# A change to a kernel

A Trainium2 kernel in raw Bass. Each change is traced through the code before it is run; then its result is given, and at the end why.

## The inputs

From the reference program:

~~~python
kernel_name = 'mk_perceiver_d2_seqx_r8_9d4441'
~~~

The reference program's inputs, by name, type and shape:

~~~text
x: float32 [128, 32, 128]
ctx_1024: float32 [128, 257, 128]
L0_xattn_Wk: float32 [128, 128]
L0_xattn_Wv: float32 [128, 128]
L0_xattn_bv: float32 [128]
L0_xattn_Wq: float32 [128, 128]
L0_xattn_bq: float32 [128]
L0_xattn_Wo: float32 [128, 128]
L0_xattn_bo: float32 [128]
L0_attn_Wq: float32 [128, 128]
L0_attn_bq: float32 [128]
L0_attn_Wk: float32 [128, 128]
L0_attn_bk: float32 [128]
L0_attn_Wv: float32 [128, 128]
L0_attn_bv: float32 [128]
L0_attn_Wpos: float32 [128, 128]
L0_attn_Wf: float32 [128, 128]
L0_attn_bf: float32 [128]
L0_attn_u: float32 [16, 8]
L0_attn_v: float32 [16, 8]
L0_attn_gamma: float32 [128]
L0_attn_beta: float32 [128]
L0_ffn_Wg: float32 [128, 8]
L0_ffn_alpha: float32 [8]
L0_ffn_ln_w: float32 [8, 128]
L0_ffn_ln_b: float32 [8, 128]
L0_ffn_fc1_w: float32 [8, 128, 512]
L0_ffn_fc1_b: float32 [8, 512]
L0_ffn_fc2_w: float32 [8, 512, 128]
L0_ffn_fc2_b: float32 [8, 128]
L1_xattn_Wq: float32 [128, 128]
L1_xattn_Wk: float32 [128, 128]
L1_xattn_Wv: float32 [128, 128]
L1_xattn_Wo: float32 [128, 128]
L1_xattn_bo: float32 [128]
L1_attn_w_q: float32 [128, 128]
L1_attn_w_k: float32 [128, 32]
L1_attn_w_v: float32 [128, 32]
L1_attn_w_o: float32 [128, 128]
L1_attn_norm_w: float32 [128]
L1_ffn_router_w: float32 [8, 128]
L1_ffn_w1: float32 [8, 128, 512]
L1_ffn_w2: float32 [8, 512, 128]
~~~

## The kernel

This version passes the check below. Parts that the changes do not touch are left out, as marked.

~~~python
from contextlib import ExitStack
import numpy as np
import concourse.bass as bass
from concourse import mybir
from concourse.alu_op_type import AluOpType as ALU
F32 = mybir.dt.float32
I32 = mybir.dt.int32
U32 = mybir.dt.uint32
ACT = mybir.ActivationFunctionType
AX = mybir.AxisListType
DS = bass.ds
P = 128
D = 128
SEQS, LEN = 128, 32
CTX = 257
B4 = P // LEN
TILES = SEQS // B4
HALF = TILES // 2
H, HD = 16, 8
G, H4 = 4, 4
KC = 96
KEYS = 3 * KC
E, F, FC = 8, 512, 4
TOPK = 2
# ... lines 25 to 27 left out
WIDTH = D + 1
# ... lines 29 to 34 left out
C_ID, C_M16, C_M4G, C_M4P, C_R4 = 0, 128, 144, 148, 152
C_CAUSAL, C_ROPE, C_PE, C_IOTA = 184, 216, 248, 280
C_TRI, C_ONES = 288, 416
C_JOB, C_BASE = 544, 544 + JOBS
# ... lines 39 to 45 stand in the diff
    c[:, C_ID:C_ID + P] = np.eye(P)
    c[p, C_M16 + p // HD] = 1.0
    c[p, C_M4G + (p // HD) % H4] = 1.0
# ... lines 49 to 62 left out
    c[:, C_PE:C_PE + LEN] = pe.T
    c[:, C_IOTA:C_IOTA + E] = np.arange(E)
    c[:, C_TRI:C_TRI + P] = (p[:, None] < p[None, :])
    c[:, C_ONES:C_ONES + P] = 1.0
    c[:, C_JOB:C_JOB + JOBS] = np.arange(JOBS) * P
# ... lines 68 to 73 stand in the diff
    c[:, C_RMS:C_RMS + 2] = 1.0 + RMS_EPS, RMS_EPS * LN_EPS
    return c
class Tile:
    def __init__(self, step, p, stage, halves=HALF, unroll=2):
        self.half, self.par, self.unroll = step + (p - stage) // unroll, (p - stage) % unroll, unroll
        self.two = self.par % 2
        self.known = isinstance(step, int)
        self.live = not self.known or 0 <= self.half < halves
# ... lines 82 to 84 left out
    def cols(self, width=P):
        return DS(self.n * width, width) if not self.known else slice(self.n * width, (self.n + 1) * width)
    def nth(self, each=1):
        return (self.n + 1) * each
    def nth_of_pair(self, each=1):
        return (self.half + 1) * each
    def past(self, back=1):
        return not self.known or self.n >= back
    def unit(self, u, back=0, each=16):
        return self.n * each + u + 1 - back
    def past_unit(self, u, back, each=16):
        return not self.known or self.n * each + u >= back
    def before(self, back=1, each=1):
        return (self.n + 1 - back) * each
def over_tiles(eng, stages, work, halves=HALF, unroll=2):
    if unroll > 2:
        halves = halves * 2 // unroll
# ... lines 102 to 112 left out
class Tail:
# ... lines 114 to 116 left out
        self.x_new = m.sem(name + "_x_new")
# ... lines 118 to 120 left out
        self.pool_step = m.sem(name + "_norm_step")
        self.steps = 1 + 3 * len(forms)
# ... lines 123 to 158 left out
    def pool(self, pool, t):
        m, nc = self.m, self.m.nc
        pool.wait_ge(self.mv_ready, t.nth())
        step = t.before(1, self.steps)
        if t.past():
            pool.wait_ge(self.pool_step, step)
        mv = self.mv[:, t.par, :]
        for out, a, b in self.forms:
            r = self.rstd[:, 0:1]
            for n, (dst, x, y, op) in enumerate(((r, mv[:, 1:2], a, ALU.mult), (r, r, b, ALU.add),
                                                 (out[:, t.cols(1)], r, C_POW, ALU.pow))):
                nc.gpsimd.tensor_tensor(dst, x, m.const[:, y:y + 1], op).then_inc(self.pool_step, 1)
                step = step + 1
                pool.wait_ge(self.pool_step, step)
        nc.gpsimd.tensor_tensor(m.MEAN[:, t.cols(1)], mv[:, 0:1], m.const[:, C_ONES:C_ONES + 1],
                                ALU.mult).then_inc(self.pool_step, 1)
def normed(m, out, t, factor):
    return m.nc.vector.tensor_scalar(out, m.X[:, t.cols()], m.MEAN[:, t.cols(1)], factor[:, t.cols(1)],
                                     ALU.subtract, ALU.mult)
class Chip:
    pass
def sinks(m, which):
    return {"z": (m.RZ, C_Z, C_Z + 1), "ln": (m.RN, C_LN, C_LN + 1), "rms": (m.RN, C_RMS, C_RMS + 1)}[which]
def setup_pass(m):
    nc = m.nc
    loaded = m.sem("weights_loaded")
    x_in = [m.sem("x_in_a"), m.sem("x_in_b")]
# ... lines 186 to 191 stand in the diff
    ones_row = c[0:1, C_ONES:C_ONES + P]
    ws = m.w
    with nc.Block() as block:
        @block.sync
        def _(sp):
            for n in range(2):
                sp.dma_start(m.X[:, n * 2048:(n + 1) * 2048].rearrange("p (t d) -> p t d", d=D),
# ... lines 199 to 204 stand in the diff
            mm = nc.tensor.matmul
            one = dict(start=True, stop=True)
            mm(m.ps[0][:, 0:D], ws["Wq0"][:, :], ws["Wk0"][:, :], **one)
            mm(m.ps[0][:, D:D + 1], ws["Wk0"][:, :], m.cols[:, m.c_bq0:m.c_bq0 + 1], **one)
            mm(m.ps[1][:, 0:D], ws["Wv0"][:, :], ws["Wo0T"][:, :], **one).then_inc(folded, 1)
            bias = [("bv0", "Wo0T", 0), ("bv_a", "Wf", 1), (None, None, 2)]
            for n, (vec, wt, row) in enumerate(bias):
                dst = m.ps[2 + n][:, 0:D]
                if vec:
                    k = m.colidx[vec]
# ... lines 215 to 225 stand in the diff
            nc.vector.tensor_scalar(m.c0[:, :], m.ps[0][:, D:D + 1], s0, None, ALU.mult).then_inc(evac, 1)
            nc.vector.tensor_copy(m.N0[:, :], m.ps[1][:, 0:D]).then_inc(evac, 1)
            for n, dst in enumerate((m.b0, m.bA, m.bX)):
                nc.vector.tensor_copy(dst[:, :], m.ps[2 + n][:, 0:D]).then_inc(evac, 1)
            nc.vector.tensor_tensor(
                m.ptab[:, :, 1:1 + LEN],
                m.ps[5][:, 0:LEN].unsqueeze(1).broadcast_to([P, H, LEN]),
                c[:, C_M16:C_M16 + H].unsqueeze(2).broadcast_to([P, H, LEN]), ALU.mult).then_inc(evac, 1)
            for k, (a, b) in enumerate(((m.colidx["bq_a"], m.colidx["u"]), (m.colidx["bq_a"], m.colidx["v"]))):
                nc.vector.tensor_tensor(m.bqu[:, k:k + 1], m.cols[:, a:a + 1], m.cols[:, b:b + 1],
                                        ALU.add).then_inc(evac, 1)
# ... lines 237 to 240 left out
def cross_one_head(m):
    nc = m.nc
    ctx_in = [m.sem("p1_ctx_in_a"), m.sem("p1_ctx_in_b")]
    rows_in = [m.sem("p1_rows_in_a"), m.sem("p1_rows_in_b")]
# ... lines 245 to 248 left out
    tail = Tail(m, "p1", [sinks(m, "ln")])
    ident = m.const[:, C_ID:C_ID + P]
    ps = m.ps
    s0 = float(D) ** -0.5
    with ExitStack() as own, nc.Block() as block:
        sb = lambda n, shape: own.enter_context(nc.sbuf_tensor("p1_" + n, shape, F32))
        ctxT = sb("ctxT", [P, 2, B4, CTX])
        ctxN = sb("ctxN", [KC, 2, B4, 3, D])
        z, o, zT, qT, oT = sb("z", [P, 2, D]), sb("o", [P, 2, D]), sb("zT", [P, 2, P]), sb("qT", [P, 2, P]), sb("oT", [P, 2, P])
        prob = sb("prob", [P, 2, KEYS])
        pT = sb("pT", [KC, 2, 3, P])
        xb = sb("xb", [P, 2, D])
        z2, z2T = sb("z2", [P, 2, D]), sb("z2T", [P, 2, P])
        nmax, total, recip = sb("nmax", [P, 2]), sb("total", [P, 4]), sb("recip", [P, 2])
# ... lines 263 to 315 left out
                    nc.tensor.matmul(ps[7][:, 0:D], oT[:, t.par, :], m.N0[:, :], start=True, stop=True).then_inc(s["y_ps"], 1)
# ... lines 317 to 321 left out
                    nc.tensor.matmul(ps[2][:, 0:P], m.M0[:, :], zT[:, t.par, :], start=True, stop=True).then_inc(s["q_ps"], 1)
# ... lines 323 to 337 left out
                    nc.tensor.transpose(ps[0][:, 0:P], z[:, t.par, :], ident).then_inc(s["zT_ps"], 1)
# ... lines 339 to 455 left out
                    nc.gpsimd.tensor_tensor(xb[:, t.par, :], m.X[:, t.cols()], m.b0[:, :], ALU.add).then_inc(s["xb"], 1)
# ... lines 457 to 461 left out
    nc, ps = m.nc, m.ps
    done, moved, stored = m.sem("p3_done"), m.sem("p3_moved"), [m.sem(f"p3_stored{n}") for n in range(4)]
    moved_a = m.sem("p3_moved_a")
    with ExitStack() as own, nc.Block() as block:
        rows = own.enter_context(nc.sbuf_tensor("p3_rows", [P, 4, H * LEN], F32))
# ... lines 467 to 499 left out
def self_attention(m, name, relative):
    nc, ps, c = m.nc, m.ps, m.const
# ... lines 502 to 506 left out
    tail = Tail(m, name, [sinks(m, "z")] + ([sinks(m, "ln")] if relative else []))
    ident = c[:, C_ID:C_ID + P]
    col = lambda n: m.cols[:, m.colidx[n]:m.colidx[n] + 1]
    scale = float(D if relative else HD) ** -0.5
# ... lines 511 to 513 left out
    with ExitStack() as own, nc.Block() as block:
        sb = lambda n, shape: own.enter_context(nc.sbuf_tensor(name + "_" + n, shape, F32))
        z, qT, kT = (sb(n, [P, 2, P]) for n in ("z", "qT", "kT"))
# ... lines 517 to 520 left out
        score, prob = sb("score", [P, 2, H * LEN]), sb("prob", [P, 2, H * LEN])
        mx, recip = sb("mx", [P, 2, H]), sb("recip", [P, 2, H])
        pT = sb("pT", [P, 2, G, P])
        o, oT, xb, zres = (sb(n, [P, 2, P]) for n in ("o", "oT", "xb", "zres"))
# ... lines 525 to 610 left out
                    nc.tensor.matmul(ps[7][:, 0:D], oT[:, t.par, :], wo, start=True, stop=True).then_inc(s["y_ps"], 1)
# ... lines 612 to 616 left out
                    nc.tensor.transpose(ps[0][:, 0:P], z[:, t.par, :], ident).then_inc(s["zT_ps"], 1)
# ... lines 618 to 772 left out
        def _(pool):
            def work(at):
# ... lines 775 to 785 left out
                if t.live:
                    pool.wait_ge(s["maxed"], t.nth())
                    sc = by_head(score[:, t.par, :])
                    nc.gpsimd.tensor_tensor(sc, sc, mx[:, t.par, :].unsqueeze(2).broadcast_to([P, H, LEN]),
                                            ALU.subtract).then_inc(s["shifted"], 1)
# ... lines 791 to 794 left out
                if t.live:
                    if t.past(2):
                        pool.wait_ge(tail.x_new, t.before(2))
# ... lines 798 to 802 left out
                    nc.gpsimd.tensor_tensor(xb[:, t.par, :], m.X[:, t.cols()], more, ALU.add).then_inc(s["xb"], 1)
# ... lines 804 to 806 left out
def causal_attention(m):
# ... lines 808 to 840 stand in the diff
                t = at(0)
                if t.live:
                    if t.past(2):
                        sp.wait_ge(joined.x_new, t.before(2))
                    sp.dma_start(y[:, t.par, :], results[t.cols(), :]).then_inc(y_in[t.par], 16)
                t = at(2)
                if t.live:
                    if t.past(2):
# ... lines 849 to 1090 stand in the diff
        return w.transpose(1, 0, 2).reshape(D, E * F)
    def second(w):
        return w.reshape(E, FC, P, D).transpose(2, 0, 1, 3).reshape(P, E * FC * D)
    return {
        "Wg": f["L0_ffn_Wg"], "router_T": f["L1_ffn_router_w"].T,
        "w1_0": first(f["L0_ffn_fc1_w"]), "w2_0": second(f["L0_ffn_fc2_w"]),
# ... lines 1097 to 1099 left out
        "b2": np.tile(f["L0_ffn_fc2_b"].reshape(1, E * D), (P, 1)), "alpha": np.tile(f["L0_ffn_alpha"][None], (P, 1)),
    }
def route(m, name, layer):
    nc, ps, c = m.nc, m.ps, m.const
    s = {n: m.sem(name + "_" + n) for n in (
        "loaded", "z", "zT_ps", "zT", "logit_ps", "logits", "best", "which", "whichf", "hot", "both", "gap", "cum", "rank_ps",
        "ranked", "prod", "slotf", "slot", "dest", "pad", "x", "go", "count_ps", "step", "exp", "mapped", "gaps")}
    SETS = 4
    scattered = [m.sem(name + f"_scattered{n}") for n in range(SETS)]
    ident = c[:, C_ID:C_ID + P]
    tri, ones = c[:, C_TRI:C_TRI + P], c[:, C_ONES:C_ONES + P]
# ... lines 1111 to 1114 left out
    with ExitStack() as own, nc.Block() as block:
        sb = lambda n, shape, dt=F32: own.enter_context(nc.sbuf_tensor(name + "_" + n, shape, dt))
        z, zT, x = sb("z", [P, 2, P]), sb("zT", [P, 2, P]), sb("x", [P, SETS, TOPK, WIDTH])
# ... lines 1118 to 1121 left out
        cum, both = sb("cum", [P, 2, E]), sb("both", [P, 2, E])
# ... lines 1123 to 1129 left out
        full, before = sb("full", [P, E, TILES]), sb("before", [P, E, E])
# ... lines 1131 to 1156 left out
                    nc.tensor.transpose(ps[t.two][:, 0:P], z[:, t.two, :], ident).then_inc(s["zT_ps"], 1)
# ... lines 1158 to 1266 left out
                    nc.vector.tensor_tensor(both[:, t.two, :], h[:, 0:E], h[:, E:2 * E], ALU.add).then_inc(s["both"], 1)
# ... lines 1268 to 1343 left out
def experts(m, name, layer):
    nc, ps = m.nc, m.ps
    s = {n: m.sem(name + "_" + n) for n in ("xT_ps", "xT", "w", "h_ps", "h", "aT", "y_ps", "y", "dest", "go")}
    SETS = 8
# ... lines 1348 to 1352 left out
    ident = m.const[:, C_ID:C_ID + P]
    biased = layer == 0
    with ExitStack() as own, nc.Block() as block:
        sb = lambda n, shape: own.enter_context(nc.sbuf_tensor(name + "_" + n, shape, F32))
# ... lines 1357 to 1482 left out
def combine(m, name):
# ... lines 1484 to 1487 left out
    x_new, stored = m.sem(name + "_x_new"), m.sem(name + "_stored")
# ... lines 1489 to 1528 left out
def build(nc, a, out, upto=99):
    m = Chip()
    m.nc = nc
    with ExitStack() as ctx:
        in_use = []
        def sem(name):
            in_use.append(nc.alloc_semaphore(name=name))
            return in_use[-1]
        def end_pass():
            nc.clear_and_free_semaphores(in_use)
            in_use.clear()
# ... lines 1540 to 1546 stand in the diff
        m.bnst, m.mv, m.rstd = sb("bnst", [P, 2, 6]), sb("mv", [P, 2, 2]), sb("rstd", [P, 4])
        m.mv_all, m.factor = sb("mv_all", [P, 2 * TILES]), sb("factor", [P, TILES])
# ... lines 1549 to 1557 left out
        m.bias = sb("bias", [P, E * F])
        m.a = a
        m.bqu = sb("bqu", [P, 2])
        m.cols, m.rows = sb("cols", [P, len(COLS)]), sb("rows", [1, 3 * D])
# ... lines 1562 to 1564 left out
        m.setup_loads = [(m.const[:, :], a["const"]), (m.cols[:, :], a["cols"]), (m.rows[:, :], a["rows"])]
        m.setup_loads += [(m.w[n][:, :], a[n]) for n in WEIGHTS]
        m.x_dram = a["x"].rearrange("(t b) i d -> t (b i) d", b=B4)
        m.ctxT_dram, m.ctxN_dram = a["ctxT"], a["ctxN"]
# ... lines 1569 to 1574 stand in the diff
        for f in passes[:upto]:
            f(m)
            m.end_pass()
# ... lines 1578 to 1584 stand in the diff
    padded = np.concatenate([ctx, np.zeros((SEQS, KEYS - CTX, D), np.float32)], 1)
    a = {
# ... lines 1587 to 1592 stand in the diff
                          f["L0_attn_beta"], f["L1_attn_norm_w"]], 1),
        "rows": np.concatenate([f["L0_xattn_bo"], f["L0_attn_bf"], f["L1_xattn_bo"]])[None],
        "Wq0": f["L0_xattn_Wq"], "Wk0": f["L0_xattn_Wk"], "Wv0": f["L0_xattn_Wv"], "Wo0T": f["L0_xattn_Wo"].T,
        "Wq_a": f["L0_attn_Wq"], "Wk_a": f["L0_attn_Wk"], "Wv_a": f["L0_attn_Wv"], "Wpos": f["L0_attn_Wpos"],
        "Wf": f["L0_attn_Wf"],
        "WqT_x": f["L1_xattn_Wq"].T, "WkT_x": f["L1_xattn_Wk"].T, "WvT_x": f["L1_xattn_Wv"].T,
        "WoT_x": f["L1_xattn_Wo"].T,
        "w_q": f["L1_attn_w_q"], "w_k": np.tile(f["L1_attn_w_k"], (1, G)),
        "w_v": np.tile(f["L1_attn_w_v"], (1, G)), "w_o": f["L1_attn_w_o"],
# ... lines 1602 to 1614 left out
~~~

## The check

Each version is built for the chip and then run in the instruction-level simulator with its race detector on. The run must end, and the outputs must be finite and agree with the reference within bounds. A version can fail by a data race, a semaphore race, a deadlock, NaN or inf, wrong values, a read of memory that it has not written, or a refusal by the build. The simulator fills memory that was never written with NaN and refuses most reads of bytes that still belong to an earlier tile.

## Change 1, to the kernel above

~~~diff
--- before.py
+++ after.py
@@ -39,7 +39,8 @@
 C_DEST, C_PAD = C_BASE + E, C_BASE + E + TOPK * TILES
 C_POW = C_PAD + PADS
 C_Z, C_LN, C_RMS = C_POW + 1, C_POW + 3, C_POW + 5
-C_ALL = C_POW + 7
+C_SECOND = C_POW + 7
+C_ALL = C_SECOND + P
 def shape_constants():
     c = np.zeros((P, C_ALL), np.float32)
     p = np.arange(P)
@@ -68,6 +69,7 @@
     c[:, C_BASE:C_BASE + E] = np.arange(E) * REGION
     c[:, C_DEST:C_DEST + TOPK * TILES] = TOPK * p[:, None] + [TOPK * P * t + k for t in range(TILES) for k in range(TOPK)]
     c[:, C_PAD:C_PAD + PADS] = TOPK * TOKENS + P * np.arange(PADS) + p[:, None]
+    c[:, C_SECOND:C_SECOND + P] = (p % 32 == 1)[:, None]
     c[:, C_POW] = -0.5
     c[:, C_Z:C_Z + 2] = 1.0, LN_EPS
     c[:, C_LN:C_LN + 2] = 1.0 + LN_EPS, LN_EPS * LN_EPS
@@ -186,6 +188,7 @@
     folded = m.sem("folded")
     evac = m.sem("fold_evacuated")
     zeroed = m.sem("setup_zeroed")
+    last_done, last_stored = m.sem("setup_last_values"), m.sem("setup_last_stored")
     tail = Tail(m, "setup", [sinks(m, "z")])
     loads = m.setup_loads
     c = m.const
@@ -199,6 +202,9 @@
                              m.x_dram[n * 16:(n + 1) * 16].rearrange("t p d -> p t d")).then_inc(x_in[n], 16)
             for dst, src in loads:
                 sp.dma_start(dst, src).then_inc(loaded, 16)
+            sp.wait_ge(last_done, 1)
+            sp.dma_start(m.vl_dram[:, :], m.last_values[:, :]).then_inc(last_stored, 16)
+            sp.wait_ge(last_stored, 16)
         @block.tensor
         def _(pe):
             pe.wait_ge(loaded, 16 * len(loads))
@@ -215,11 +221,13 @@
                     mm(dst, m.cols[:, k:k + 1].broadcast_to([D, P]), ws[wt][:, :], start=True, stop=False)
                 mm(dst, ones_row, m.rows[0:1, row * D:(row + 1) * D], start=not vec, stop=True).then_inc(folded, 1)
             mm(m.ps[5][:, 0:LEN], ws["Wpos"][:, :], c[:, C_PE:C_PE + LEN], **one).then_inc(folded, 1)
+            mm(m.ps[6][:, 0:D], ws["ctx_last"][:, :], ws["WvT_x"][:, :], **one).then_inc(folded, 1)
         @block.vector
         def _(dve):
             nc.vector.memset(m.ptab[:, :, :], 0.0).then_inc(zeroed, 1)
             tail.dve_all(dve, x_in)
-            dve.wait_ge(folded, 5)
+            dve.wait_ge(folded, 6)
+            nc.vector.tensor_copy(m.last_values[:, :], m.ps[6][:, 0:D]).then_inc(last_done, 1)
             dve.wait_ge(zeroed, 1)
             s0 = float(D) ** -0.5
             nc.vector.tensor_scalar(m.M0[:, :], m.ps[0][:, 0:D], 1.0, None, ALU.mult).then_inc(evac, 1)
@@ -808,33 +816,38 @@
     self_attention(m, "p8", False)
 def cross_many_heads(m):
     nc, ps, c = m.nc, m.ps, m.const
-    N = B4 * G
-    AHEAD = 4
     LAST = 2 * P
     s = {n: m.sem("p6_" + n) for n in (
-        "z", "zT_ps", "zT", "q_ps", "q", "k_ps", "k", "v_ps", "v", "v_last", "scores", "maxed", "probs", "recip",
-        "normed", "pT_ps", "pT", "last_ps", "last", "o_ps", "masked", "oT", "y_ps", "xb")}
+        "z", "zT_ps", "zT", "q_ps", "q", "k_ps", "k", "v_ps", "v", "scores", "last", "maxed", "shifted", "mT_ps", "mT",
+        "p_last", "sT", "probs", "sums_ps", "masked", "halves", "recip", "oT", "y_ps", "xb", "zeroed")}
     ctx_in = [m.sem("p6_ctx_in_a"), m.sem("p6_ctx_in_b")]
+    vl_in = [m.sem("p6_vl_in_a"), m.sem("p6_vl_in_b")]
     experts_in = m.sem("p6_experts_in")
     y_in, added = [m.sem("p6_y_in_a"), m.sem("p6_y_in_b")], m.sem("p6_added")
     tail = Tail(m, "p6", [sinks(m, "z"), sinks(m, "rms")])
     ident = c[:, C_ID:C_ID + P]
+    ones, second = c[:, C_ONES:C_ONES + P], c[:, C_SECOND:C_SECOND + P]
     s0 = float(D) ** -0.5
+    quad = m.quad[:, :].rearrange("p (g n) -> p g n", g=G)
     with ExitStack() as own, nc.Block() as block:
         sb = lambda n, shape: own.enter_context(nc.sbuf_tensor("p6_" + n, shape, F32))
         ctxT = sb("ctxT", [P, 2, B4, CTX])
         z, zT, oT, xb = (sb(n, [P, 2, P]) for n in ("z", "zT", "oT", "xb"))
         q_all = sb("q_all", [P, 2, B4, H4, LEN])
-        kT = sb("kT", [P, 2, CTX])
-        v, v_last = sb("v", [P, 2, 2, P]), sb("v_last", [G, 2, P])
-        prob = sb("prob", [P, 2, G, CTX])
-        nmax, total, recip = (sb(n, [P, N]) for n in ("nmax", "total", "recip"))
-        pT, p_last = sb("pT", [P, 2, 2, P]), sb("p_last", [G, 2, P])
-        masked = sb("masked", [P, H4, LEN])
+        kT, v, vl = sb("kT", [P, B4, CTX]), sb("v", [P, B4, 2, P]), sb("vl", [P, 2, B4, LEN])
+        nm, nmT, p_last = sb("nm", [P, 2, P]), sb("nmT", [P, 2, P]), sb("p_last", [P, B4, P])
+        pT = sb("pT", [P, 2, G, 2 * P])
+        masked = sb("masked", [P, 2, H4, LEN])
+        halves, recip = sb("halves", [P, 2, LEN]), sb("recip", [P, LEN])
         y = sb("y", [P, 2, TOPK * D])
         joined = Tail(m, "p6_joined", [sinks(m, "z")], (sb("bnst", [P, 2, 6]), sb("mv", [P, 2, 2]), sb("rstd", [P, 4])))
         gates = m.gates[:, :, :].rearrange("p t k -> p (t k)")
         results = m.ys_dram[0:TOPK * TOKENS, :].rearrange("(n k) d -> n (k d)", k=TOPK)
+        last_values = m.vl_dram.rearrange("(t b) (g e) -> g t b e", b=B4, g=G)
+        def seq(t, b, back=0):
+            return t.unit(b, back, B4)
+        def past(t, b, back):
+            return t.past_unit(b, back, B4)
         @block.sync
         def _(sp):
             def work(at):
@@ -849,242 +862,265 @@
                         sp.wait_ge(s["v_ps"], t.before(2, B4))
                     sp.dma_start(ctxT[:, t.par], m.ctxT_dram[:, t.cols(B4 * CTX)].rearrange(
                         "d (b k) -> d b k", k=CTX)).then_inc(ctx_in[t.par], 16)
+                    if t.past(2):
+                        sp.wait_ge(s["sums_ps"], t.before(2, B4))
+                    sp.dma_start(vl[0:P:LEN, t.par], last_values[:, DS(t.n, 1)].rearrange(
+                        "g a b e -> g (a b) e")).then_inc(vl_in[t.par], 16)
             sp.dma_start(m.w1[:, :], m.a["w1_1"]).then_inc(experts_in, 16)
             sp.dma_start(m.w2[:, :], m.a["w2_1"]).then_inc(experts_in, 16)
             over_tiles(sp, 2, work)
             sp.wait_ge(experts_in, 32)
         @block.tensor
         def _(pe):
-            def scores(t, u):
-                b, g = u // G, u % G
+            mm = nc.tensor.matmul
+            def scores(t, b):
                 pe.wait_ge(s["q"], t.nth())
-                pe.wait_ge(s["k"], t.unit(b, 0, B4))
-                if t.past_unit(u, 2):
-                    pe.wait_ge(s["probs"], t.unit(u, 2))
-                rows = slice(32 * g, 32 * g + 32)
-                nc.tensor.matmul(ps[3 + u % 2][:, 0:CTX], q_all[rows, t.par, b], kT[rows, b % 2, :],
-                                 start=True, stop=True, tile_position=(32 * g, 0)).then_inc(s["scores"], 1)
+                pe.wait_ge(s["k"], seq(t, b))
+                if past(t, b, 2):
+                    pe.wait_ge(s["probs"], seq(t, b, 2))
+                for g in range(G):
+                    rows = slice(32 * g, 32 * g + 32)
+                    last = mm(quad[:, g, 0:CTX], q_all[rows, t.par, b], kT[rows, b, :],
+                              start=True, stop=True, tile_position=(32 * g, 0))
+                last.then_inc(s["scores"], 1)
+            def scores_turned(t, b, following):
+                pe.wait_ge(s["mT"], seq(t, b))
+                if following.live:
+                    pe.wait_ge(s["maxed"], seq(t, b, -1))
+                else:
+                    pe.wait_ge(s["probs"], seq(t, b, 1))
+                for n in range(2):
+                    for g in range(G):
+                        rows = slice(32 * g, 32 * g + 32)
+                        mm(quad[:, g, n * P:(n + 1) * P], kT[rows, b, n * P:(n + 1) * P], q_all[rows, t.par, b],
+                           start=True, stop=False, tile_position=(32 * g, 0))
+                    for g in range(G):
+                        two = slice(32 * g, 32 * g + 2)
+                        last = mm(quad[:, g, n * P:(n + 1) * P], second[two, :], nmT[two, b % 2, :],
+                                  start=False, stop=True, tile_position=(32 * g, 0))
+                last.then_inc(s["sT"], 1)
             def keys(t, b):
                 pe.wait_ge(ctx_in[t.par], t.nth_of_pair(16))
-                if t.past_unit(b, 1, B4):
-                    pe.wait_ge(s["k"], t.unit(b, 1, B4))
-                nc.tensor.matmul(ps[1][:, 0:CTX], m.w["WkT_x"][:, :], ctxT[:, t.par, b, :],
-                                 start=True, stop=True).then_inc(s["k_ps"], 1)
+                if past(t, b, 1):
+                    pe.wait_ge(s["k"], seq(t, b, 1))
+                mm(ps[4][:, 0:CTX], m.w["WkT_x"][:, :], ctxT[:, t.par, b, :], start=True, stop=True).then_inc(s["k_ps"], 1)
             def values(t, b):
-                pe.wait_ge(ctx_in[t.par], t.nth_of_pair(16))
-                if t.past_unit(b, 1, B4):
-                    pe.wait_ge(s["v"], t.unit(b, 1, B4))
-                    pe.wait_ge(s["v_last"], t.unit(b, 1, B4))
+                if past(t, b, 1):
+                    pe.wait_ge(s["v"], seq(t, b, 1))
                 for n in range(2):
-                    nc.tensor.matmul(ps[2][:, n * P:(n + 1) * P], ctxT[:, t.par, b, n * P:(n + 1) * P],
-                                     m.w["WvT_x"][:, :], start=True, stop=True)
-                nc.tensor.matmul(ps[2][0:G, LAST:LAST + P], ctxT[:, t.par, b, LAST:LAST + 1].broadcast_to([P, G]),
-                                 m.w["WvT_x"][:, :], start=True, stop=True).then_inc(s["v_ps"], 1)
-            def turn(t, u):
-                b, g = u // G, u % G
-                pe.wait_ge(s["normed"], t.unit(u))
-                bank = ps[5 + u % 2]
-                if t.past_unit(u, 2):
-                    pe.wait_ge(s["pT"], t.unit(u, 2))
-                if u % 2 and t.past_unit(b, 1, B4):
-                    pe.wait_ge(s["last"], t.unit(b, 1, B4))
+                    last = mm(ps[5][:, n * P:(n + 1) * P], ctxT[:, t.par, b, n * P:(n + 1) * P],
+                              m.w["WvT_x"][:, :], start=True, stop=True)
+                last.then_inc(s["v_ps"], 1)
+            def weigh(t, b):
+                pe.wait_ge(s["probs"], seq(t, b))
+                pe.wait_ge(s["v"], seq(t, b))
+                pe.wait_ge(s["p_last"], seq(t, b))
+                pe.wait_ge(vl_in[t.par], t.nth_of_pair(16))
+                if past(t, b, 1):
+                    pe.wait_ge(s["masked"], seq(t, b, 1))
                 for n in range(2):
-                    last = nc.tensor.transpose(bank[:, n * P:(n + 1) * P], prob[:, b % 2, g, n * P:(n + 1) * P], ident)
-                last.then_inc(s["pT_ps"], 1)
-                if g == G - 1:
-                    nc.tensor.transpose(bank[0:G, LAST:LAST + P], prob[:, b % 2, :, LAST], ident).then_inc(s["last_ps"], 1)
-            def weigh(t, u):
-                b, g = u // G, u % G
-                pe.wait_ge(s["pT"], t.unit(u))
-                pe.wait_ge(s["v"], t.unit(b, 0, B4))
-                if g == 0 and t.past_unit(b, 1, B4):
-                    pe.wait_ge(s["masked"], t.unit(b, 1, B4))
+                    for g in range(G):
+                        rows = slice(32 * g, 32 * g + 32)
+                        mm(ps[6][rows, 0:P], v[:, b, n, rows], pT[:, b % 2, g, n * P:(n + 1) * P],
+                           start=(n == 0), stop=False, tile_position=(0, 32 * g), skip_group_check=True)
+                for g in range(G):
+                    rows, one = slice(32 * g, 32 * g + 32), slice(32 * g, 32 * g + 1)
+                    mm(ps[6][rows, 0:P], vl[one, t.par, b, :], p_last[one, b, :],
+                       start=False, stop=True, tile_position=(32 * g, 32 * g), skip_group_check=True)
                 for n in range(2):
-                    nc.tensor.matmul(ps[7][32 * g:32 * g + 32, 0:P], v[:, b % 2, n, 32 * g:32 * g + 32],
-                                     pT[:, u % 2, n, :], start=(n == 0), stop=(n == 1),
-                                     tile_position=(0, 32 * g), skip_group_check=True).then_inc(s["o_ps"], 1)
-                if g == G - 1:
-                    pe.wait_ge(s["last"], t.unit(b, 0, B4))
-                    pe.wait_ge(s["v_last"], t.unit(b, 0, B4))
-                    nc.tensor.matmul(ps[7][:, 0:P], v_last[:, b % 2, :], p_last[:, b % 2, :], start=False, stop=True,
-                                     skip_group_check=True).then_inc(s["o_ps"], 1)
+                    for g in range(G):
+                        rows = slice(32 * g, 32 * g + 32)
+                        mm(ps[6][rows, P:2 * P], ones[:, 0:32], pT[:, b % 2, g, n * P:(n + 1) * P],
+                           start=(n == 0), stop=False, tile_position=(0, 32 * g), skip_group_check=True)
+                for g in range(G):
+                    rows, one = slice(32 * g, 32 * g + 32), slice(32 * g, 32 * g + 1)
+                    last = mm(ps[6][rows, P:2 * P], ones[one, 0:32], p_last[one, b, :],
+                              start=False, stop=True, tile_position=(32 * g, 32 * g), skip_group_check=True)
+                last.then_inc(s["sums_ps"], 1)
+            def turn_max(t, u, b, cur, nxt, prev):
+                pe.wait_ge(s["shifted"], seq(t, u))
+                if b == 1 and nxt.live:
+                    pe.wait_ge(s["zT"], nxt.nth())
+                elif b == 2 and nxt.live:
+                    pe.wait_ge(s["q"], nxt.nth())
+                elif b == 3 and prev.live:
+                    pe.wait_ge(tail.x_new, prev.nth())
+                elif past(t, u, 1):
+                    pe.wait_ge(s["mT"], seq(t, u, 1))
+                nc.tensor.transpose(ps[7][:, 0:P], nm[:, u % 2, :], ident).then_inc(s["mT_ps"], 1)
             def steps(at):
                 cur, nxt, prev = at(3), at(2), at(4)
-                for n in range(N):
-                    t, b = (cur, n // G + 2) if n // G + 2 < B4 else (nxt, n // G + 2 - B4)
-                    if n % G == 1 and t.live:
-                        keys(t, b)
-                    t, u = (cur, n + AHEAD) if n + AHEAD < N else (nxt, n + AHEAD - N)
+                for b in range(B4):
+                    if cur.live:
+                        scores_turned(cur, b, cur if b + 1 < B4 else nxt)
+                    t, u = (cur, b - 1) if b else (prev, B4 - 1)
+                    if t.live:
+                        weigh(t, u)
+                    t, u = (cur, b + 1) if b + 1 < B4 else (nxt, 0)
+                    if t.live:
+                        turn_max(t, u, b, cur, nxt, prev)
+                    t, u = (cur, b + 2) if b + 2 < B4 else (nxt, b + 2 - B4)
                     if t.live:
                         scores(t, u)
-                    t, b = (cur, n // G + 1) if n // G + 1 < B4 else (nxt, 0)
-                    if n % G == 2 and t.live:
-                        values(t, b)
+                    t, u = (cur, b + 3) if b + 3 < B4 else (nxt, b + 3 - B4)
+                    if t.live:
+                        keys(t, u)
                     if cur.live:
-                        turn(cur, n)
-                    t, u = (cur, n - 1) if n else (prev, N - 1)
-                    if t.live:
-                        weigh(t, u)
-                    if n == 3 and prev.live:
-                        pe.wait_ge(s["oT"], prev.nth(B4))
-                        nc.tensor.matmul(ps[0][:, 2 * P:3 * P], oT[:, prev.par, :], m.w["WoT_x"][:, :],
-                                         start=True, stop=True).then_inc(s["y_ps"], 1)
-                    if n == 5 and nxt.live:
+                        values(cur, b)
+                    if b == 0 and nxt.live:
                         pe.wait_ge(s["z"], nxt.nth())
-                        if nxt.past(2):
-                            pe.wait_ge(tail.x_new, nxt.before(2))
-                        nc.tensor.transpose(ps[0][:, 0:P], z[:, nxt.par, :], ident).then_inc(s["zT_ps"], 1)
-                    if n == 7 and nxt.live:
+                        if cur.live:
+                            pe.wait_ge(s["mT"], seq(cur, 1))
+                        nc.tensor.transpose(ps[7][:, P:2 * P], z[:, nxt.par, :], ident).then_inc(s["zT_ps"], 1)
+                    if b == 1 and nxt.live:
                         pe.wait_ge(s["zT"], nxt.nth())
-                        nc.tensor.matmul(ps[0][:, P:2 * P], m.w["WqT_x"][:, :], zT[:, nxt.par, :],
-                                         start=True, stop=True).then_inc(s["q_ps"], 1)
+                        if cur.live:
+                            pe.wait_ge(s["mT"], seq(cur, 2))
+                        mm(ps[7][:, P:2 * P], m.w["WqT_x"][:, :], zT[:, nxt.par, :], start=True, stop=True).then_inc(s["q_ps"], 1)
+                    if b == 2 and prev.live:
+                        pe.wait_ge(s["oT"], seq(prev, B4 - 1))
+                        if cur.live:
+                            pe.wait_ge(s["mT"], seq(cur, 3))
+                        mm(ps[7][:, P:2 * P], oT[:, prev.par, :], m.w["WoT_x"][:, :], start=True, stop=True).then_inc(s["y_ps"], 1)
             over_tiles(pe, 4, steps)
         @block.scalar
         def _(act):
             def steps(at):
                 cur, nxt = at(3), at(2)
-                for n in range(N):
-                    t, u = (cur, n + AHEAD) if n + AHEAD < N else (nxt, n + AHEAD - N)
+                for b in range(B4):
+                    if cur.live:
+                        act.wait_ge(s["sT"], seq(cur, b))
+                        if past(cur, b, 2):
+                            act.wait_ge(s["sums_ps"], seq(cur, b, 2))
+                        nc.scalar.activation(pT[:, b % 2], quad[:, :, 0:2 * P], ACT.Exp).then_inc(s["probs"], 1)
+                    t, u = (cur, b + 1) if b + 1 < B4 else (nxt, 0)
                     if t.live:
-                        act.wait_ge(s["maxed"], t.unit(u))
-                        if t.past_unit(u, 8):
-                            act.wait_ge(s["pT_ps"], t.unit(u, 8))
-                        if u % G == 0 and t.past_unit(u // G, 2, B4):
-                            act.wait_ge(s["last_ps"], t.unit(u // G, 2, B4))
-                        nc.scalar.activation(prob[:, u // G % 2, u % G, :], ps[3 + u % 2][:, 0:CTX], ACT.Exp,
-                                             bias=nmax[:, u:u + 1], accum_out=total[:, u:u + 1]).then_inc(s["probs"], 1)
-                    t, b = (cur, n // G + 2) if n // G + 2 < B4 else (nxt, n // G + 2 - B4)
-                    if n % G == 1 and t.live:
-                        act.wait_ge(s["k_ps"], t.unit(b, 0, B4))
-                        if t.past_unit(b, 2, B4):
-                            act.wait_ge(s["scores"], t.unit(b * G + G - 1, 2 * G))
-                        nc.scalar.activation(kT[:, b % 2, :], ps[1][:, 0:CTX], ACT.Copy).then_inc(s["k"], 1)
-                    t, b = (cur, n // G + 1) if n // G + 1 < B4 else (nxt, 0)
-                    if n % G == 2 and t.live:
-                        act.wait_ge(s["v_ps"], t.unit(b, 0, B4))
-                        act.wait_ge(s["v_last"], t.unit(b, 0, B4))
-                        if t.past_unit(b, 2, B4):
-                            act.wait_ge(s["o_ps"], t.unit(b, 2, B4) * 9)
-                        nc.scalar.activation(v[:, b % 2], ps[2][:, 0:2 * P].rearrange("p (n d) -> p n d", n=2),
+                        act.wait_ge(s["mT"], seq(t, u))
+                        if past(t, u, 4):
+                            act.wait_ge(s["sums_ps"], seq(t, u, 4))
+                        nc.scalar.activation(p_last[:, u, :], nmT[:, u % 2, :], ACT.Exp).then_inc(s["p_last"], 1)
+                    t, u = (cur, b + 3) if b + 3 < B4 else (nxt, b + 3 - B4)
+                    if t.live:
+                        act.wait_ge(s["k_ps"], seq(t, u))
+                        if past(t, u, 4):
+                            act.wait_ge(s["sT"], seq(t, u, 4))
+                        nc.scalar.activation(kT[:, u, :], ps[4][:, 0:CTX], ACT.Copy).then_inc(s["k"], 1)
+                    if cur.live:
+                        act.wait_ge(s["v_ps"], seq(cur, b))
+                        if past(cur, b, 4):
+                            act.wait_ge(s["sums_ps"], seq(cur, b, 4))
+                        nc.scalar.activation(v[:, b], ps[5][:, 0:2 * P].rearrange("p (n d) -> p n d", n=2),
                                              ACT.Copy).then_inc(s["v"], 1)
-                    if n % G == 3 and cur.live:
-                        b = n // G
-                        act.wait_ge(s["last_ps"], cur.unit(b, 0, B4))
-                        act.wait_ge(s["pT"], cur.unit(n))
-                        if cur.past_unit(b, 2, B4):
-                            act.wait_ge(s["o_ps"], cur.unit(b, 2, B4) * 9)
-                        nc.scalar.activation(p_last[:, b % 2, :], ps[6][0:G, LAST:LAST + P], ACT.Copy).then_inc(s["last"], 1)
-                    if n == 5 and nxt.live:
+                    if b == 0 and nxt.live:
                         act.wait_ge(s["zT_ps"], nxt.nth())
                         if nxt.past(2):
                             act.wait_ge(s["q_ps"], nxt.before(2))
-                        nc.scalar.activation(zT[:, nxt.par, :], ps[0][:, 0:P], ACT.Copy, scale=s0).then_inc(s["zT"], 1)
+                        nc.scalar.activation(zT[:, nxt.par, :], ps[7][:, P:2 * P], ACT.Copy, scale=s0).then_inc(s["zT"], 1)
             over_tiles(act, 4, steps)
         def gate(t, k):
             n = t.n * TOPK + k
             return gates[:, n:n + 1] if t.known else gates[:, DS(n, 1)]
         @block.vector
         def _(dve):
+            heads = c[:, C_M4G:C_M4G + H4]
+            def mask(t, b):
+                dve.wait_ge(s["sums_ps"], seq(t, b))
+                if past(t, b, 1):
+                    dve.wait_ge(s["halves"], seq(t, b, 1))
+                nc.vector.tensor_tensor(masked[:, :, :, :], ps[6][:, 0:2 * P].rearrange("p (k h i) -> p k h i", k=2, h=H4),
+                                        heads.unsqueeze(1).unsqueeze(3).broadcast_to([P, 2, H4, LEN]),
+                                        ALU.mult).then_inc(s["masked"], 1)
+            def finish(t, b):
+                dve.wait_ge(s["masked"], seq(t, b))
+                if past(t, b, 1):
+                    dve.wait_ge(s["oT"], seq(t, b, 1))
+                nc.vector.tensor_reduce(halves[:, :, :], masked[:, :, :, :].rearrange("p k h i -> p k i h"), AX.X,
+                                        ALU.add).then_inc(s["halves"], 1)
+                dve.wait_ge(s["halves"], seq(t, b))
+                nc.vector.reciprocal(recip[:, :], halves[:, 1, :]).then_inc(s["recip"], 1)
+                dve.wait_ge(s["recip"], seq(t, b))
+                if b == 0 and t.past(2):
+                    dve.wait_ge(s["y_ps"], t.before(2))
+                nc.vector.tensor_tensor(oT[:, t.par, b * LEN:(b + 1) * LEN], halves[:, 0, :], recip[:, :],
+                                        ALU.mult).then_inc(s["oT"], 1)
+            def largest(t, b):
+                dve.wait_ge(s["scores"], seq(t, b))
+                if past(t, b, 2):
+                    dve.wait_ge(s["mT_ps"], seq(t, b, 2))
+                nc.vector.tensor_copy(nm[:, b % 2, 0:P:32], quad[:, :, LAST]).then_inc(s["last"], 1)
+                nc.vector.tensor_reduce(nm[:, b % 2, 1:P:32], quad[:, :, 0:CTX], AX.X, ALU.max,
+                                        negate=True).then_inc(s["maxed"], 1)
+                dve.wait_ge(s["maxed"], seq(t, b))
+                nc.vector.tensor_tensor(nm[:, b % 2, 0:P:32], nm[:, b % 2, 0:P:32], nm[:, b % 2, 1:P:32],
+                                        ALU.add).then_inc(s["shifted"], 1)
             def steps(at):
                 cur, nxt, prev = at(3), at(2), at(4)
-                for n in range(N):
-                    t, u = (cur, n + AHEAD) if n + AHEAD < N else (nxt, n + AHEAD - N)
+                for b in range(B4):
+                    if b == 0 and nxt.live:
+                        dve.wait_ge(joined.pool_step, nxt.nth(joined.steps))
+                        if nxt.past(2):
+                            dve.wait_ge(s["zT_ps"], nxt.before(2))
+                        normed(m, z[:, nxt.par, :], nxt, m.RZ).then_inc(s["z"], 1)
+                    done, u0 = (cur, b - 1) if b else (prev, B4 - 1)
+                    if done.live:
+                        mask(done, u0)
+                    t, u = (cur, b + 1) if b + 1 < B4 else (nxt, 0)
                     if t.live:
-                        dve.wait_ge(s["scores"], t.unit(u))
-                        nc.vector.tensor_reduce(nmax[:, u:u + 1], ps[3 + u % 2][:, 0:CTX], AX.X, ALU.max,
-                                                negate=True).then_inc(s["maxed"], 1)
-                    t, b = (cur, n // G + 1) if n // G + 1 < B4 else (nxt, 0)
-                    if n % G == 2 and t.live:
-                        dve.wait_ge(s["v_ps"], t.unit(b, 0, B4))
-                        if t.past_unit(b, 2, B4):
-                            dve.wait_ge(s["o_ps"], t.unit(b, 2, B4) * 9)
-                        nc.vector.tensor_tensor(v_last[:, b % 2, :].rearrange("p (g n) -> p g n", g=G),
-                                                ps[2][0:G, LAST:LAST + P].rearrange("p (g n) -> p g n", g=G),
-                                                c[0:G, C_ID:C_ID + G].unsqueeze(2).broadcast_to([G, G, 32]),
-                                                ALU.mult).then_inc(s["v_last"], 1)
-                    if cur.live:
-                        dve.wait_ge(s["pT_ps"], cur.unit(n))
-                        if n % G == G - 1:
-                            dve.wait_ge(s["last_ps"], cur.unit(n // G, 0, B4))
-                        if cur.past_unit(n, 2):
-                            b2, g2 = (n - 2) // G, (n - 2) % G
-                            dve.wait_ge(s["o_ps"], (cur.n * B4 + b2) * 9 + 2 * g2 + 2)
-                        nc.vector.tensor_copy(pT[:, n % 2], ps[5 + n % 2][:, 0:2 * P].rearrange(
-                            "p (n k) -> p n k", n=2)).then_inc(s["pT"], 1)
-                    t, b = (cur, n // G - 1) if n else (prev, B4 - 1)
-                    if n % G == 0 and t.live:
-                        dve.wait_ge(s["o_ps"], t.unit(b, 0, B4) * 9)
-                        if t.past_unit(b, 1, B4):
-                            dve.wait_ge(s["oT"], t.unit(b, 1, B4))
-                        nc.vector.tensor_tensor(masked[:, :, :], ps[7][:, 0:P].rearrange("p (h i) -> p h i", h=H4),
-                                                c[:, C_M4G:C_M4G + H4].unsqueeze(2).broadcast_to([P, H4, LEN]),
-                                                ALU.mult).then_inc(s["masked"], 1)
-                        dve.wait_ge(s["masked"], t.unit(b, 0, B4))
-                        if b == 0 and t.past(2):
-                            dve.wait_ge(s["y_ps"], t.before(2))
-                        nc.vector.tensor_reduce(oT[:, t.par, b * LEN:(b + 1) * LEN],
-                                                masked[:, :, :].rearrange("p h i -> p i h"), AX.X,
-                                                ALU.add).then_inc(s["oT"], 1)
-                    t, u = (cur, n + AHEAD - 1) if n + AHEAD - 1 < N else (nxt, n + AHEAD - 1 - N)
+                        dve.wait_ge(s["mT_ps"], seq(t, u))
+                        if past(t, u, 2):
+                            dve.wait_ge(s["sT"], seq(t, u, 2))
+                            dve.wait_ge(s["p_last"], seq(t, u, 2))
+                        nc.vector.tensor_copy(nmT[:, u % 2, :], ps[7][:, 0:P]).then_inc(s["mT"], 1)
+                    t, u = (cur, b + 2) if b + 2 < B4 else (nxt, b + 2 - B4)
                     if t.live:
-                        dve.wait_ge(s["probs"], t.unit(u))
-                        if t.past_unit(u, N):
-                            dve.wait_ge(s["normed"], t.unit(u, N))
-                        nc.vector.reciprocal(recip[:, u:u + 1], total[:, u:u + 1]).then_inc(s["recip"], 1)
+                        largest(t, u)
+                    if done.live:
+                        finish(done, u0)
                     t = at(1)
-                    if n == 9 and t.live:
+                    if b == 0 and t.live:
                         dve.wait_ge(y_in[t.par], t.nth_of_pair(16))
                         x = m.X[:, t.cols()]
                         nc.vector.scalar_tensor_tensor(x, y[:, t.par, 0:D], gate(t, 0), x, ALU.mult,
                                                        ALU.add).then_inc(added, 1)
-                    if n == 10 and t.live:
+                    if b == 1 and t.live:
                         dve.wait_ge(added, t.nth())
                         x = m.X[:, t.cols()]
                         nc.vector.scalar_tensor_tensor(x, y[:, t.par, D:2 * D], gate(t, 1), x, ALU.mult,
                                                        ALU.add).then_inc(joined.x_new, 1)
-                    if n == 11 and t.live:
+                    if b == 2 and t.live:
                         joined.dve(dve, t)
-                    if n == 3 and nxt.live:
-                        dve.wait_ge(joined.pool_step, nxt.nth(joined.steps))
+                    if b == 1 and nxt.live:
+                        dve.wait_ge(s["q_ps"], nxt.nth())
                         if nxt.past(2):
-                            dve.wait_ge(s["zT_ps"], nxt.before(2))
-                        normed(m, z[:, nxt.par, :], nxt, m.RZ).then_inc(s["z"], 1)
-                    if n == 4 and prev.live:
+                            dve.wait_ge(s["sT"], nxt.before(2, B4))
+                        nc.vector.tensor_tensor(
+                            q_all[:, nxt.par],
+                            ps[7][:, P:2 * P].rearrange("p (b i) -> p b i", i=LEN).unsqueeze(2).broadcast_to(
+                                [P, B4, H4, LEN]),
+                            heads.unsqueeze(1).unsqueeze(3).broadcast_to([P, B4, H4, LEN]),
+                            ALU.mult).then_inc(s["q"], 1)
+                    if b == 2 and prev.live:
                         dve.wait_ge(s["y_ps"], prev.nth())
                         dve.wait_ge(s["xb"], prev.nth())
-                        nc.vector.tensor_tensor(m.X[:, prev.cols()], ps[0][:, 2 * P:3 * P], xb[:, prev.par, :],
+                        nc.vector.tensor_tensor(m.X[:, prev.cols()], ps[7][:, P:2 * P], xb[:, prev.par, :],
                                                 ALU.add).then_inc(tail.x_new, 1)
                         tail.dve(dve, prev)
-                    if n == 8 and nxt.live:
-                        dve.wait_ge(s["q_ps"], nxt.nth())
-                        if nxt.past(2):
-                            dve.wait_ge(s["scores"], nxt.before(2, N))
-                        nc.vector.tensor_tensor(
-                            q_all[:, nxt.par],
-                            ps[0][:, P:2 * P].rearrange("p (b i) -> p b i", i=LEN).unsqueeze(2).broadcast_to(
-                                [P, B4, H4, LEN]),
-                            c[:, C_M4G:C_M4G + H4].unsqueeze(1).unsqueeze(3).broadcast_to([P, B4, H4, LEN]),
-                            ALU.mult).then_inc(s["q"], 1)
+            nc.vector.memset(nm[:, :, :], 0.0).then_inc(s["zeroed"], 1)
+            dve.wait_ge(s["zeroed"], 1)
             over_tiles(dve, 4, steps)
         @block.gpsimd
         def _(pool):
             def steps(at):
-                cur, nxt, prev = at(3), at(2), at(4)
-                for n in range(N):
-                    t, u = (cur, n + AHEAD - 1) if n + AHEAD - 1 < N else (nxt, n + AHEAD - 1 - N)
-                    if t.live:
-                        pool.wait_ge(s["recip"], t.unit(u))
-                        p = prob[:, u // G % 2, u % G, :]
-                        nc.gpsimd.tensor_tensor(p, p, recip[:, u:u + 1].broadcast_to([P, CTX]),
-                                                ALU.mult).then_inc(s["normed"], 1)
-                    if n == 2 and prev.live:
+                prev = at(4)
+                for b in range(B4):
+                    if b == 0 and prev.live:
                         if prev.past(2):
                             pool.wait_ge(tail.x_new, prev.before(2))
                         nc.gpsimd.tensor_tensor(xb[:, prev.par, :], m.X[:, prev.cols()], m.bX[:, :], ALU.add).then_inc(s["xb"], 1)
-                    if n == 5 and prev.live:
+                    if b == 2 and at(1).live:
+                        joined.pool(pool, at(1))
+                    if b == 3 and prev.live:
                         tail.pool(pool, prev)
-                    if n == 12 and at(1).live:
-                        joined.pool(pool, at(1))
             over_tiles(pool, 4, steps)
 def lay_out_experts(f):
     def first(w):
@@ -1540,7 +1576,9 @@
             nc.all_engine_barrier()
         m.sem, m.end_pass = sem, end_pass
         sb = lambda name, shape, dt=F32: ctx.enter_context(nc.sbuf_tensor("sb_" + name, shape, dt))
-        m.ps = [ctx.enter_context(nc.psum_tensor(f"bank{n}", [P, 512], F32)) for n in range(8)]
+        m.quad = ctx.enter_context(nc.psum_tensor("quad", [P, 4 * 512], F32))
+        m.ps = [m.quad[:, n * 512:(n + 1) * 512] for n in range(4)]
+        m.ps += [ctx.enter_context(nc.psum_tensor(f"bank{n}", [P, 512], F32)) for n in range(4, 8)]
         m.X = sb("X", [P, TILES * D])
         m.MEAN, m.RZ, m.RN = sb("MEAN", [P, TILES]), sb("RZ", [P, TILES]), sb("RN", [P, TILES])
         m.const = sb("const", [P, C_ALL])
@@ -1569,6 +1607,8 @@
         m.bd_dram = nc.dram_tensor("bd_scores", [SEQS, LEN, H * LEN], F32).ap()
         m.xs_dram = nc.dram_tensor("expert_inputs", [SPARE + E * P, WIDTH], F32).ap()
         m.ys_dram = nc.dram_tensor("expert_outputs", [TOPK * TOKENS + PADS * P, D], F32).ap()
+        m.vl_dram = nc.dram_tensor("last_values", [SEQS, D], F32).ap()
+        m.last_values = sb("last_values", [SEQS, D])
         m.out_dram = out.rearrange("(t b) i d -> t (b i) d", b=B4)
         passes = [setup_pass, cross_one_head, relative_scores, relative_attention,
                   experts_one, cross_many_heads, causal_attention, experts_two]
@@ -1578,7 +1618,7 @@
 COLS = ("bq0", "bv0", "bv_a", "bq_a", "bk_a", "u", "v", "gamma", "beta", "norm_w")
 WEIGHTS = {"Wq0": 128, "Wk0": 128, "Wv0": 128, "Wo0T": 128, "Wq_a": 128, "Wk_a": 128, "Wv_a": 128,
            "Wpos": 128, "Wf": 128, "WqT_x": 128, "WkT_x": 128, "WvT_x": 128, "WoT_x": 128,
-           "w_q": 128, "w_k": 128, "w_v": 128, "w_o": 128}
+           "w_q": 128, "w_k": 128, "w_v": 128, "w_o": 128, "ctx_last": 128}
 def lay_out(i):
     f = {k: np.asarray(v) for k, v in i.items()}
     ctx = f["ctx_1024"]
@@ -1587,6 +1627,7 @@
         "x": f["x"],
         "ctxT": ctx.transpose(2, 0, 1).reshape(D, SEQS * CTX),
         "ctxN": padded.reshape(TILES, B4, 3, KC, D).transpose(0, 3, 1, 2, 4).reshape(TILES, KC, B4 * 3 * D),
+        "ctx_last": ctx[:, CTX - 1].T,
         "const": shape_constants(),
         "cols": np.stack([f["L0_xattn_bq"], f["L0_xattn_bv"], f["L0_attn_bv"], f["L0_attn_bq"], f["L0_attn_bk"],
                           f["L0_attn_u"].reshape(-1), f["L0_attn_v"].reshape(-1), f["L0_attn_gamma"],
~~~

### Trace

1. The diff, in order.
   - Constants: `C_SECOND`, P new columns holding `p % 32 == 1`.
   - `setup_pass`: semaphores `last_done` and `last_stored`, a store of `m.last_values` to `vl_dram`, one matmul into bank 6, `folded` 5 becomes 6.
   - `cross_many_heads`: new buffers `kT`, `v`, `vl`, `nm`, `nmT`, `p_last`, `pT`, `masked`, `halves`, `recip`. The PE, ACT and VectorE queues are rewritten over banks 0-3 (`quad`), 4 (keys), 5 (values), 6 (outputs and sums), 7 (max transpose in 0:P, z/q/y in P:2P); GpSimd's loses the multiplication by `recip`, and SP's gains a `sums_ps` wait and the `vl` load.
   - `build`: `m.quad` of 2048 fp32, `ps[0..3]` become views of it, plus `vl_dram` and `last_values`. `WEIGHTS` and `lay_out` gain `ctx_last`.

2. Setup. `folded` is raised by the Wv0 product (1), three biases (3), Wpos (1) and the new matmul (1), which gives 6 as awaited. `ctx_last` is [D, SEQS], so bank 6 holds [SEQS, D] = last context row times `WvT_x`, the product the old value matmul made. `loaded` counts `len(loads)`, which grows with the entry. SP waits `last_done` 1, stores, and waits 16; the pass then ends before p6 reads DRAM. Closed.

3. Space. PSUM is 4 + 4 = 8 banks, exactly full. Persistent SBUF growth is 512 B three times, and p6 grows by about 5.8 KB. A total cannot be formed from the printed lines, and the growth is small.

4. Layout of the mathematics. `nm` columns 32g hold last score minus max, and columns 32g+1 hold minus max. After the transpose these are rows 32g and 32g+1 of `nmT`. `second[two, :]` is 0 for the first row and 1 for the second, so the K=2 matmul adds minus max to every key row. `Exp` then gives pT[key, g, n*P+query]. Row 32g of `p_last` is the weight of key 256. Keys 0..255 come from two blocks of 128 plus this one: 257 in all.

5. Accumulation bits. In `scores_turned` bank g gets start for n=0, then the add, then start for n=1. That start clears the bits but not the finished n=0 data. Row tile 32g writes only bank g, so different row tiles never share a bank there. In `weigh`, the sums start after the value group has stopped, in other columns. The K=1 matmuls use row tile 32g into quadrant g only. The Trainium skill's PSUM page reports the measured collision for different row tiles of one mode in one bank × quadrant; each quadrant sees one row tile of that mode.

6. Are the divisors right? `ones[:, 0:32]` sums the keys per query into all 32 partitions of quadrant g. The mask with `heads` selects h = (p//8)%4 for both halves, and the reduction over h leaves one term. The denominator is near or above 1 because the maximum contributes about exp(0). No division by zero arises.

7. The `quad` rotation, tile 0. `scores(0)` issues at b=2 of the prologue. `turn_max(0)` waits `shifted` 1, so `scores(1)` behind it cannot overwrite a bank being reduced. Then `scores_turned(0)` waits `mT` 1 and `maxed` 0+0+1+1 = 2, so scores(1) has been consumed. `scores(2)` waits `probs` 3-2 = 1, after exp(0). Middle, tile 5 b=3: `maxed` 20+3+2 = 25 is tile 6's first. Last, tile 31 b=3: the following tile is dead, so `probs` 127 is awaited, and no further scores exist.

8. Does the unawaited `s["last"]` leave a hazard? `largest` copies the last score, reduces, waits `maxed`, then adds. The copy precedes the reduction on VectorE, whose queue the Trainium skill calls strict FIFO, and the awaited increment belongs to the later instruction. The copy has therefore finished both for the add and for PE's overwrite. Closed, though this is one of the thinner orderings.

9. Bank 7 between ACT and DVE. At b=0 the z transpose waits `mT` of (cur,1), so the DVE copy is done before ACT can be released to read P:2P. `turn_max` at b=1 waits `zT`, at b=2 waits `q`, and at b=3 waits `tail.x_new` of prev. Thus PE never writes while either reads. In the drain, y(31) waits oT(31,3), which DVE issues after x_new(30). In the prologue, `scores(nxt,0)` has already waited `q` before `turn_max(nxt,0)`. No overlap remains.

10. Buffer reuse.
   - `pT[b%2]` waits `sums_ps` two back; `p_last[u]` and `v[b]` wait four back, matching four slots.
   - `kT[u]` waits `sT` four back, which follows both readers.
   - `nmT` waits `sT` and `p_last` two back; `nm` waits `mT_ps` two back.
   - `q_all` waits all of `sT` of tile n-2.
   - `vl` is reloaded after `sums_ps` of tile n-2.
   - `halves` waits `oT`, and `masked` waits `halves`.

11. Can the queues lock? PE step b needs mT(b) and maxed(b+1), both from DVE step b-1. DVE step b needs sums_ps(b-1), mT_ps(b+1) and scores(b+2), issued by PE in that same order. At b=1 PE waits `zT`, which ACT reaches after k(3) and v(0), both issued by PE at b=0. At b=2 it waits `q`, after q_ps from b=1. At b=3 it waits x_new(prev), whose y_ps comes from b=2. SP at step i waits sums_ps of tile i-4, made by PE at b=0 before that step's first new key load is needed at b=1. Tile i-2's `vl` is wanted one step later. No cycle.

12. Initial contents. `nm` is memset entirely and awaited, so the transpose reads no unwritten columns. `vl` is loaded on partitions 0, 32, 64, 96 and only these are read. Its partition step is in dim 0, as the skill's DMA rules want. The source view [4,4,32] matches the destination [4,4,32]. `exp` over unused `nmT` rows gives 1 or exp(-max), finite for ordinary scores.

13. Operand forms. `q_all[rows, t.par, b]` is now the moving operand, [32,4,32], against a 128-column output: equal element counts, but whether the builder accepts that shape is not shown. GpSimd keeps only SBUF operands, and VectorE has at most one PSUM tensor input each time.

14. Weighing. No fault was found in orders, counts or values. The riskiest new access is the overwrite of `quad` by `scores_turned`, closed by the `maxed` wait at `seq(t, b, -1)`. Residual doubt lies in the builder's view of the new operand shapes and in unseen lines. The forecast is a pass.

Verdict before the run: it passes the check (chance of passing: 75 in 100).

### Result

The version passed the check.

## Why change 1 passed

A near version failed with a data race:

~~~text
PsumBankConflict: PSUM bank conflict (core 0): PE WRITE(quad) and the earlier Activation READ(quad) both use PSUM bank 0, partitions 0-31, and nothing orders them: the earlier instruction is Activation instruction #1453 and engine PE is only synchronized with Activation instructions through #1452.
Prior Instruction I-10813 : ACT Activation wait:S[p6_sums_ps]>=125 out=[dt.float32@p6_pT_set:[[2048, 128], [1, 1024]]] in=[dt.float32@quad_set:[[2048, 128], [512, 4], [1, 256]], 0, 1, 0] func=ActivationFunctionType.Exp  update:S[p6_probs]++1
[cut]
~~~

From that version to this one:

~~~diff
--- before.py
+++ after.py
@@ -888,4 +888,6 @@
                 if following.live:
                     pe.wait_ge(s["maxed"], seq(t, b, -1))
+                else:
+                    pe.wait_ge(s["probs"], seq(t, b, 1))
                 for n in range(2):
                     for g in range(G):
~~~

`scores_turned` overwrites banks 0-3 of `quad`, which the `Exp` of the previous sequence reads. While more scores follow, the order is indirect. `scores(t, b+1)` waits `probs` two back, so it follows the `Exp` of b-1. The `maxed` wait at `seq(t, b, -1)` then shows that those scores were written and reduced.

At tile 31, b=3, `following` is dead, so no later scores supply that link. The line that keeps it right is `pe.wait_ge(s["probs"], seq(t, b, 1))`: 124 + 3 + 1 - 1 = 127, the count raised by the `Exp` of (31, 2).

The near version lacks that `else`. Its message names that reader: the wait `p6_sums_ps` >= 125 is `seq(cur, 2, 2)` = 124 + 2 + 1 - 2. PE was synchronized only through Activation #1452, likely the `v` copy of (31, 1), which `values(31, 2)` awaits. The `Exp` is #1453. The PE write is not identified; it is likely the first matmul of `scores_turned(31, 3)`, g=0, bank 0.

The deciding rule, from the message, is that accesses by two engines to one bank and the same partitions must be ordered. The Trainium skill's PSUM page states the same per bank × quadrant.

The trace in hindsight. Step 7 decided it: it ran tile 31, b=3, found the following tile dead, and gave `probs` 127, the wait whose absence broke the near version. Step 14 names only the `maxed` wait as the closing line; the last trip needs the `probs` wait, which step 7 had supplied. Step 8 draws completion from VectorE's strict FIFO queue, which the skill states as a queue rule; the simulator accepted the order, and the chip was not run. Step 13 left the `[32,4,32]` moving operand open, and the pass shows that the build accepts it. Step 3 formed no SBUF total; the build found room.

To carry over. When a pipelined loop's buffer reuse is ordered only through the next item's work, run the last trip, where that item is absent, and find the wait or drain that covers the buffer's last reader.
